# First full version: hand-synchronised windowed GQA attention plus tensor-train complex FFN with two post-layernorms, eight cores in data parallel

A Trainium2 kernel in raw Bass for eight cores, reviewed for correctness before it was run.

## The reference

~~~python
import numpy as np
import jax
import jax.numpy as jnp
def _softmax(x, axis=-1):
    return jax.nn.softmax(x, axis=axis)
def _gelu(x):
    return jax.nn.gelu(x, approximate=True)
def _silu(x):
    return jax.nn.silu(x)
def _sigmoid(x):
    return jax.nn.sigmoid(x)
def _layernorm(x, axis=-1, eps=1e-5):
    m = jnp.mean(x, axis=axis, keepdims=True)
    v = jnp.var(x, axis=axis, keepdims=True)
    return (x - m) / jnp.sqrt(v + eps)
def _scatter_add(tgt, idx, src, axis=0):
    return tgt.at[idx].add(src)
def _segment_sum(src, seg, n):
    return jax.ops.segment_sum(src, seg, n)
kernel_name = 'mk_seq_postln_d1_jaxref_1024_7c282a'
def setup_inputs(seed: int = 0):
    np.random.seed(seed)
    _w = jnp.asarray
    def _L0_attn_setup():
        import jax, jax.numpy as jnp
        import numpy as np
        DIM = 1024
        NUM_HEADS = 16
        NUM_KV_HEADS = 2
        HEAD_DIM = DIM // NUM_HEADS
        REPEATS = NUM_HEADS // NUM_KV_HEADS
        WINDOW = 256
        HALF = WINDOW // 2
        BATCH, SEQ = (2, 2048)
        key = jax.random.key(seed)
        ks = jax.random.split(key, 9)
        sc = 1.0 / np.sqrt(DIM)
        return {'x': jax.random.normal(ks[0], (BATCH, SEQ, DIM), jnp.float32), 'Wq': jax.random.normal(ks[1], (DIM, NUM_HEADS * HEAD_DIM), jnp.float32) * sc, 'bq': jax.random.normal(ks[2], (NUM_HEADS * HEAD_DIM,), jnp.float32) * 0.01, 'Wk': jax.random.normal(ks[3], (DIM, NUM_KV_HEADS * HEAD_DIM), jnp.float32) * sc, 'bk': jax.random.normal(ks[4], (NUM_KV_HEADS * HEAD_DIM,), jnp.float32) * 0.01, 'Wv': jax.random.normal(ks[5], (DIM, NUM_KV_HEADS * HEAD_DIM), jnp.float32) * sc, 'bv': jax.random.normal(ks[6], (NUM_KV_HEADS * HEAD_DIM,), jnp.float32) * 0.01, 'Wo': jax.random.normal(ks[7], (DIM, DIM), jnp.float32) * sc, 'bo': jax.random.normal(ks[8], (DIM,), jnp.float32) * 0.01}
    _L0_attn_in = _L0_attn_setup()
    def _L0_ffn_setup():
        import jax, jax.numpy as jnp
        import numpy as np
        OUT_FEATURES = 512
        IN_FEATURES = 512
        def _unfold_tt(G1, G2):
            W = jnp.einsum('abcd,cefg->abefdg', G1, G2)
            return W.reshape(OUT_FEATURES, IN_FEATURES)
        key = jax.random.key(seed)
        ks = jax.random.split(key, 5)
        std = np.sqrt(2.0 / IN_FEATURES).astype(np.float32)
        x = jax.random.normal(ks[0], (8, 4096, 2 * IN_FEATURES), dtype=jnp.float32)
        G1_R = jax.random.uniform(ks[1], (1, 32, 4, 32), jnp.float32, -std, std)
        G2_R = jax.random.uniform(ks[2], (4, 16, 1, 16), jnp.float32, -std, std)
        G1_I = jax.random.uniform(ks[3], (1, 32, 4, 32), jnp.float32, -std, std)
        G2_I = jax.random.uniform(ks[4], (4, 16, 1, 16), jnp.float32, -std, std)
        bias_real = jnp.zeros((OUT_FEATURES,), jnp.float32)
        bias_imag = jnp.zeros((OUT_FEATURES,), jnp.float32)
        return {'x': x, 'G1_R': G1_R, 'G2_R': G2_R, 'G1_I': G1_I, 'G2_I': G2_I, 'bias_real': bias_real, 'bias_imag': bias_imag}
    _L0_ffn_in = _L0_ffn_setup()
    _d = {
        "L0_attn_x": _L0_attn_in["x"],
        "L0_attn_Wq": _L0_attn_in["Wq"],
        "L0_attn_bq": _L0_attn_in["bq"],
        "L0_attn_Wk": _L0_attn_in["Wk"],
        "L0_attn_bk": _L0_attn_in["bk"],
        "L0_attn_Wv": _L0_attn_in["Wv"],
        "L0_attn_bv": _L0_attn_in["bv"],
        "L0_attn_Wo": _L0_attn_in["Wo"],
        "L0_attn_bo": _L0_attn_in["bo"],
        "L0_ffn_G1_R": _L0_ffn_in["G1_R"],
        "L0_ffn_G2_R": _L0_ffn_in["G2_R"],
        "L0_ffn_G1_I": _L0_ffn_in["G1_I"],
        "L0_ffn_G2_I": _L0_ffn_in["G2_I"],
        "L0_ffn_bias_real": _L0_ffn_in["bias_real"],
        "L0_ffn_bias_imag": _L0_ffn_in["bias_imag"],
    }
    _x0 = _d["L0_attn_x"]
    _d["L0_attn_x"] = jax.random.normal(jax.random.fold_in(jax.random.key(seed), 1), (16, 2048, 1024), dtype=_x0.dtype)
    del _x0
    return _d
def reference(L0_attn_x, L0_attn_Wq, L0_attn_bq, L0_attn_Wk, L0_attn_bk, L0_attn_Wv, L0_attn_bv, L0_attn_Wo, L0_attn_bo, L0_ffn_G1_R, L0_ffn_G2_R, L0_ffn_G1_I, L0_ffn_G2_I, L0_ffn_bias_real, L0_ffn_bias_imag):
    def _L0_attn_ref(x, Wq, bq, Wk, bk, Wv, bv, Wo, bo):
        import jax, jax.numpy as jnp
        import numpy as np
        DIM = 1024
        NUM_HEADS = 16
        NUM_KV_HEADS = 2
        HEAD_DIM = DIM // NUM_HEADS
        REPEATS = NUM_HEADS // NUM_KV_HEADS
        WINDOW = 256
        HALF = WINDOW // 2
        BATCH, SEQ = (2, 2048)
        b, s, _ = x.shape
        q = (x @ Wq + bq).reshape(b, s, NUM_HEADS, HEAD_DIM).transpose(0, 2, 1, 3)
        k = (x @ Wk + bk).reshape(b, s, NUM_KV_HEADS, HEAD_DIM).transpose(0, 2, 1, 3)
        v = (x @ Wv + bv).reshape(b, s, NUM_KV_HEADS, HEAD_DIM).transpose(0, 2, 1, 3)
        kp = jnp.pad(k, ((0, 0), (0, 0), (HALF, HALF), (0, 0)))
        vp = jnp.pad(v, ((0, 0), (0, 0), (HALF, HALF), (0, 0)))
        idx = jnp.arange(s)[:, None] + jnp.arange(WINDOW)[None, :]
        k_win = kp[:, :, idx]
        v_win = vp[:, :, idx]
        qg = q.reshape(b, NUM_KV_HEADS, REPEATS, s, HEAD_DIM)
        scores = jnp.einsum('bgrsd,bgswd->bgrsw', qg, k_win)
        probs = jax.nn.softmax(scores, axis=-1)
        out = jnp.einsum('bgrsw,bgswd->bgrsd', probs, v_win)
        out = out.reshape(b, NUM_HEADS, s, HEAD_DIM).transpose(0, 2, 1, 3).reshape(b, s, DIM)
        return out @ Wo + bo
    def _L0_ffn_ref(x, G1_R, G2_R, G1_I, G2_I, bias_real, bias_imag):
        import jax, jax.numpy as jnp
        import numpy as np
        OUT_FEATURES = 512
        IN_FEATURES = 512
        def _unfold_tt(G1, G2):
            W = jnp.einsum('abcd,cefg->abefdg', G1, G2)
            return W.reshape(OUT_FEATURES, IN_FEATURES)
        W_real = _unfold_tt(G1_R, G2_R)
        W_imag = _unfold_tt(G1_I, G2_I)
        x_real, x_imag = jnp.split(x, 2, axis=-1)
        out_real = x_real @ W_real.T - x_imag @ W_imag.T + bias_real
        out_imag = x_real @ W_imag.T + x_imag @ W_real.T + bias_imag
        return jnp.concatenate([out_real, out_imag], axis=-1)
    x = L0_attn_x
    x = _layernorm(x + _L0_attn_ref(x, L0_attn_Wq, L0_attn_bq, L0_attn_Wk, L0_attn_bk, L0_attn_Wv, L0_attn_bv, L0_attn_Wo, L0_attn_bo), axis=-1)
    x = _layernorm(x + _L0_ffn_ref(x, L0_ffn_G1_R, L0_ffn_G2_R, L0_ffn_G1_I, L0_ffn_G2_I, L0_ffn_bias_real, L0_ffn_bias_imag), axis=-1)
    return x
~~~

## The kernel

A first version; none has passed the check yet.

Each core takes two sequences of the batch and runs the whole layer in one software pipeline over 32 row tiles: projections, sliding-window attention, output projection, layernorm, complex FFN and the second layernorm. Matmuls are bf16 with fp32 accumulation. The softmax uses a constant shift and gets its denominator from a ones column beside V. All projection results rotate through three PSUM banks, and `wlist`/`tlist` fix the order of use, from which the semaphore thresholds are derived. The FFN weights are unfolded on chip from the tensor-train cores.

~~~python
import numpy as np
import ml_dtypes
import concourse.bass as bass
import concourse.mybir as mybir
from concourse.ap import AP
from concourse.bass_utils import run_bass_kernel_spmd
F32 = mybir.dt.float32
BF16 = mybir.dt.bfloat16
AF = mybir.ActivationFunctionType
ALU = mybir.AluOpType
D = 1024
NT = 32
SEQT = 16
NG = 8
EPS = 1e-5
SHIFT = -32.0
KTW = 18 * 128
VBW = 18 * 130
PAIRS = [(0, 0), (0, 1), (2, 0), (2, 1), (1, 0), (1, 1)]
EXPOS = {0: 0, 2: 2048, 1: 4096}
def build_nc():
    nc = bass.Bass("TRN2", target_bir_lowering=False)
    def dram_in(name, shape, dt=F32):
        return nc.dram_tensor(name, shape, dt, kind="ExternalInput").ap()
    x_d = dram_in("x", [NT * 128, D])
    wq_d = dram_in("wq", [D, D])
    bq_d = dram_in("bq", [128, 8])
    wk_d = dram_in("wk", [D, 128])
    bk_d = dram_in("bk", [128, 1])
    wv_d = dram_in("wv", [D, 128])
    bv_d = dram_in("bv", [128])
    wo_d = dram_in("wo", [D, D])
    bo_d = dram_in("bo", [D])
    g1_d = [dram_in("g1r", [128, 32]), dram_in("g1i", [128, 32])]
    g2_d = [dram_in("g2r", [4, 256]), dram_in("g2i", [4, 256])]
    beta_d = dram_in("beta", [D])
    ident_d = dram_in("ident", [128, 128], BF16)
    mask_d = dram_in("mask", [128, 256], BF16)
    dmask_d = dram_in("dmask", [128, 512], BF16)
    y_d = nc.dram_tensor("y", [NT * 128, D], F32, kind="ExternalOutput").ap()
    def sb(name, cols, dt):
        return nc.alloc_sbuf_tensor(name, [128, cols], dt).ap()
    wq_sb = sb("wq_sb", 8192, BF16)
    wo_sb = sb("wo_sb", 8192, BF16)
    wk_sb = sb("wk_sb", 1024, BF16)
    wv_sb = sb("wv_sb", 1024, BF16)
    wrt = sb("wrt", 2048, BF16)
    wit = sb("wit", 2048, BF16)
    witn = sb("witn", 2048, BF16)
    x_bf = sb("x_bf", 4 * D, BF16)
    XT = sb("XT", 2 * 4096, BF16)
    QT = sb("QT", 2 * 4096, BF16)
    KT = sb("KT", 2 * KTW, BF16)
    VB = sb("VB", 2 * VBW, BF16)
    EX = sb("EX", 2 * 6144, BF16)
    attn = sb("attn", 2 * D, BF16)
    attnT = sb("attnT", 2 * D, BF16)
    xr = sb("xr", 4 * D, F32)
    x1 = sb("x1", 2 * D, BF16)
    x1T = sb("x1T", 2 * D, BF16)
    xb = sb("xb", 4 * D, F32)
    Rrec = sb("Rrec", 16, F32)
    st1 = sb("st1", 12, F32)
    st2 = sb("st2", 12, F32)
    mv1 = sb("mv1", 4, F32)
    mv2 = sb("mv2", 4, F32)
    ln1 = sb("ln1", 2, F32)
    ln2 = sb("ln2", 2, F32)
    rs1 = sb("rs1", 2, F32)
    rs2 = sb("rs2", 2, F32)
    bq_sb = sb("bq_sb", 8, F32)
    bk_sb = sb("bk_sb", 1, F32)
    bv_b = sb("bv_b", 128, F32)
    bo_b = sb("bo_b", D, F32)
    beta_b = sb("beta_b", D, F32)
    shift = sb("shift", 1, F32)
    eps = sb("eps", 1, F32)
    ident = sb("ident_s", 128, BF16)
    mask = sb("mask_s", 256, BF16)
    dmask = sb("dmask_s", 512, BF16)
    g1b = sb("g1b", 64, BF16)
    g2b = sb("g2b", 512, BF16)
    gexp = sb("gexp", 8192, BF16)
    pS = nc.alloc_psum_tensor("pS", [128, 1024], F32).ap()
    pA = nc.alloc_psum_tensor("pA", [128, 1024], F32).ap()
    pT = nc.alloc_psum_tensor("pT", [128, 1024], BF16).ap()
    pW = [nc.alloc_psum_tensor(f"pW{i}", [128, 512], F32).ap() for i in range(3)]
    def ap(base, offset, dims):
        return AP(base.tensor, offset, dims)
    def sem(name):
        return nc.alloc_semaphore(name)
    d_const = sem("d_const")
    d_gates = sem("d_gates")
    d_wkv = sem("d_wkv")
    d_wq = [sem("d_wq0"), sem("d_wq1")]
    d_wo = sem("d_wo")
    d_xbf = [sem(f"d_xbf{i}") for i in range(4)]
    d_xr = [sem(f"d_xr{i}") for i in range(4)]
    d_y = [sem(f"d_y{i}") for i in range(4)]
    pe_w = sem("pe_w")
    pe_t = sem("pe_t")
    pe_s = sem("pe_s")
    pe_a = sem("pe_a")
    act_w = sem("act_w")
    act_e = sem("act_e")
    act_ln = sem("act_ln")
    act_r1 = sem("act_r1")
    act_r2 = sem("act_r2")
    dve_i = sem("dve_i")
    dve_g = sem("dve_g")
    dve_w = sem("dve_w")
    dve_t = sem("dve_t")
    dve_m = sem("dve_m")
    dve_n = sem("dve_n")
    dve_rc = sem("dve_rc")
    dve_st = sem("dve_st")
    dve_v1 = sem("dve_v1")
    dve_v2 = sem("dve_v2")
    dve_x1 = sem("dve_x1")
    dve_o = sem("dve_o")
    gp_i = sem("gp_i")
    gp_r = sem("gp_r")
    gp_b = sem("gp_b")
    wlist = [("G", n) for n in range(8)]
    wlist += [("K", 0), ("V", 0)] + [("Q", n) for n in range(8)]
    tlist = [("X", n) for n in range(8)]
    for i in range(NT + 2):
        g, j = i // 4, i % 4
        qkv = g + 1 < NG
        if qkv:
            wlist.append(("Q", (g + 1) * 8 + 2 * j))
        if 0 <= i - 2:
            tlist.append(("1", i - 2))
        if qkv:
            wlist.append(("Q", (g + 1) * 8 + 2 * j + 1))
        if 0 <= i - 1 < NT:
            tlist.append(("A", i - 1))
        if 0 <= i - 2:
            wlist += [("F", 2 * (i - 2)), ("F", 2 * (i - 2) + 1)]
        if 0 <= i - 1 < NT:
            wlist += [("O", 2 * (i - 1)), ("O", 2 * (i - 1) + 1)]
        if qkv:
            if j == 0:
                wlist.append(("K", g + 1))
            wlist.append(("V", (g + 1) * 4 + j))
        if i + 8 < NT:
            tlist.append(("X", i + 8))
    wpos = {u: n for n, u in enumerate(wlist)}
    tpos = {u: n for n, u in enumerate(tlist)}
    by_act = ("G", "Q", "K")
    wempty = []
    n_act = n_dve = 0
    for u in wlist:
        if u[0] in by_act:
            n_act += 1
            wempty.append((act_w, n_act))
        else:
            n_dve += 1
            wempty.append((dve_w, n_dve))
    def emptied(u):
        return wempty[wpos[u]]
    def vready(t):
        return emptied(("V", 0 if t < 4 else t))
    def bank(u):
        return pW[wpos[u] % 3]
    with nc.Block() as blk:
        @blk.sync
        def _(sp):
            sp.dma_start(ident, ident_d).then_inc(d_const, 16)
            sp.dma_start(mask, mask_d).then_inc(d_const, 16)
            sp.dma_start(dmask, dmask_d).then_inc(d_const, 16)
            sp.dma_start(bq_sb, bq_d).then_inc(d_const, 16)
            sp.dma_start(bk_sb, bk_d).then_inc(d_const, 16)
            sp.dma_start(bv_b, ap(bv_d, 0, [[0, 128], [1, 128]])).then_inc(d_const, 16)
            sp.dma_start(bo_b, ap(bo_d, 0, [[0, 128], [1, D]])).then_inc(d_const, 16)
            sp.dma_start(beta_b, ap(beta_d, 0, [[0, 128], [1, D]])).then_inc(d_const, 16)
            for t in range(4):
                sp.dma_start(xr[:, t * D:(t + 1) * D], x_d[t * 128:(t + 1) * 128, :]).then_inc(d_xr[t], 16)
            for r in range(NT):
                t = r + 4
                if t < NT:
                    sp.wait_ge(dve_x1, r + 1)
                    sp.dma_start(xr[:, t % 4 * D:(t % 4 + 1) * D],
                                 x_d[t * 128:(t + 1) * 128, :]).then_inc(d_xr[t % 4], 16)
                sp.wait_ge(dve_o, r + 1)
                sp.dma_start(y_d[r * 128:(r + 1) * 128, :],
                             xb[:, r % 4 * D:(r % 4 + 1) * D]).then_inc(d_y[r % 4], 16)
            for s in range(4):
                sp.wait_ge(d_y[s], NT // 4 * 16)
        @blk.gpsimd
        def _(gp):
            for m in range(2):
                gp.dma_start(g1b[:, m * 32:(m + 1) * 32], g1_d[m]).then_inc(d_gates, 16)
                gp.dma_start(g2b[:, m * 256:(m + 1) * 256],
                             ap(g2_d[m], 0, [[256, 4], [0, 32], [1, 256]])).then_inc(d_gates, 16)
            def load_x(t):
                gp.dma_start(x_bf[:, t % 4 * D:(t % 4 + 1) * D],
                             x_d[t * 128:(t + 1) * 128, :]).then_inc(d_xbf[t % 4], 16)
            for t in range(4):
                load_x(t)
            gp.dma_start(ap(wk_sb, 0, [[1024, 128], [128, 8], [1, 128]]),
                         ap(wk_d, 0, [[128, 128], [128 * 128, 8], [1, 128]])).then_inc(d_wkv, 16)
            gp.dma_start(ap(wv_sb, 0, [[1024, 128], [128, 8], [1, 128]]),
                         ap(wv_d, 0, [[128, 128], [128 * 128, 8], [1, 128]])).then_inc(d_wkv, 16)
            for h in range(2):
                for c in range(8):
                    gp.dma_start(wq_sb[:, c * 1024 + h * 512:c * 1024 + (h + 1) * 512],
                                 wq_d[c * 128:(c + 1) * 128, h * 512:(h + 1) * 512]).then_inc(d_wq[h], 16)
            gp.memset(KT[:, 0:128], 0.0)
            gp.memset(KT[:, 17 * 128:19 * 128], 0.0)
            gp.memset(KT[:, 35 * 128:36 * 128], 0.0).then_inc(gp_i, 1)
            for t in range(4, 8):
                gp.wait_ge(pe_t, tpos[("X", t - 4)] + 1)
                load_x(t)
            for c in range(8):
                gp.dma_start(wo_sb[:, c * 1024:(c + 1) * 1024], wo_d[c * 128:(c + 1) * 128, :]).then_inc(d_wo, 16)
            for t in range(8, 12):
                gp.wait_ge(pe_t, tpos[("X", t - 4)] + 1)
                load_x(t)
            gp.wait_ge(d_const, 8 * 16)
            for i in range(NT + 2):
                t = i + 11
                if 12 <= t < NT:
                    gp.wait_ge(pe_t, tpos[("X", t - 4)] + 1)
                    load_x(t)
                if i < NT:
                    gp.wait_ge(d_xr[i % 4], (i // 4 + 1) * 16)
                    gp.tensor_tensor(xr[:, i % 4 * D:(i % 4 + 1) * D], xr[:, i % 4 * D:(i % 4 + 1) * D],
                                     bo_b, ALU.add).then_inc(gp_r, 1)
                r = i - 2
                if r >= 0:
                    gp.wait_ge(dve_x1, r + 1)
                    if r >= 4:
                        gp.wait_ge(d_y[r % 4], r // 4 * 16)
                    gp.tensor_tensor(xb[:, r % 4 * D:(r % 4 + 1) * D], x1[:, r % 2 * D:(r % 2 + 1) * D],
                                     beta_b, ALU.add).then_inc(gp_b, 1)
        @blk.tensor
        def _(pe):
            def take_w(u):
                n = wpos[u]
                if n >= 3:
                    pe.wait_ge(*wempty[n - 3])
                return pW[n % 3]
            def take_t(u):
                n = tpos[u]
                if n >= 1:
                    pe.wait_ge(dve_t, n)
            def gates(n):
                m, dc = n // 4, n % 4
                if dc == 0:
                    pe.wait_ge(dve_g, m + 1)
                p = take_w(("G", n))
                for e in range(16):
                    i = pe.matmul(p[:, e * 32:(e + 1) * 32],
                                  gexp[:, e * 512 + dc * 128:e * 512 + (dc + 1) * 128],
                                  g1b[:, m * 32:(m + 1) * 32], start=True, stop=True)
                i.then_inc(pe_w, 1)
            def xt(t):
                pe.wait_ge(d_xbf[t % 4], (t // 4 + 1) * 16)
                take_t(("X", t))
                for c in range(8):
                    i = pe.transpose(pT[:, c * 128:(c + 1) * 128],
                                     x_bf[:, t % 4 * D + c * 128:t % 4 * D + (c + 1) * 128], ident)
                i.then_inc(pe_t, 1)
            def rhs_x(g, c):
                return ap(XT, g % 2 * 4096 + c * 128, [[8192, 128], [1024, 4], [1, 128]])
            def k_proj(g):
                p = take_w(("K", g))
                for c in range(8):
                    i = pe.matmul(p, wk_sb[:, c * 128:(c + 1) * 128], rhs_x(g, c), start=c == 0, stop=c == 7)
                i.then_inc(pe_w, 1)
            def v_tile(p, col, t):
                for c in range(8):
                    i = pe.matmul(p[:, col:col + 128],
                                  XT[:, t // 4 % 2 * 4096 + t % 4 * 1024 + c * 128:
                                     t // 4 % 2 * 4096 + t % 4 * 1024 + (c + 1) * 128],
                                  wv_sb[:, c * 128:(c + 1) * 128], start=c == 0, stop=c == 7)
                return i
            def q_proj(n):
                g, t = n // 8, n % 8
                p = take_w(("Q", n))
                for c in range(8):
                    i = pe.matmul(p, wq_sb[:, c * 1024 + t * 128:c * 1024 + (t + 1) * 128], rhs_x(g, c),
                                  start=c == 0, stop=c == 7)
                i.then_inc(pe_w, 1)
            def scores(s, k):
                c, pair = PAIRS[k]
                n = 6 * s + k
                if n >= 1:
                    pe.wait_ge(act_e, n)
                b, sl = s // SEQT, s % SEQT
                for gq in range(2):
                    i = pe.matmul(pS[:, gq * 512:(gq + 1) * 512],
                                  KT[64 * gq:64 * gq + 64, b * KTW + (sl + c) * 128:b * KTW + (sl + c + 1) * 128],
                                  ap(QT, 64 * gq * 8192 + s // 4 % 2 * 4096 + pair * 2048 + s % 4 * 128,
                                     [[8192, 64], [512, 4], [1, 128]]),
                                  start=True, stop=True, tile_position=(64 * gq, 0))
                i.then_inc(pe_s, 1)
            def av(p, pair):
                b, sl = p // SEQT, p % SEQT
                if pair == 0:
                    pe.wait_ge(dve_m, 2 * p + 2)
                    pe.wait_ge(act_e, 6 * p + 6)
                    pe.wait_ge(*vready(min(p + 1, b * SEQT + SEQT - 1)))
                if 2 * p + pair >= 1:
                    pe.wait_ge(dve_n, 2 * p + pair)
                for gq in range(2):
                    for c in range(3):
                        for hh in range(4):
                            e0 = p % 2 * 6144 + EXPOS[c] + pair * 1024 + gq * 512 + hh * 128
                            v0 = b * VBW + (sl + c) * 130 + gq * 65
                            i = pe.matmul(pA[:, gq * 512 + hh * 65:gq * 512 + (hh + 1) * 65],
                                          EX[:, e0:e0 + 128], VB[:, v0:v0 + 65],
                                          start=c == 0 and hh == 0, stop=c == 2 and hh == 3)
                i.then_inc(pe_a, 1)
            def attn_t(p):
                pe.wait_ge(dve_n, 2 * p + 2)
                take_t(("A", p))
                for c in range(8):
                    i = pe.transpose(pT[:, c * 128:(c + 1) * 128],
                                     attn[:, p % 2 * D + c * 128:p % 2 * D + (c + 1) * 128], ident)
                i.then_inc(pe_t, 1)
            def x1_t(r):
                pe.wait_ge(dve_x1, r + 1)
                take_t(("1", r))
                for c in range(8):
                    i = pe.transpose(pT[:, c * 128:(c + 1) * 128],
                                     x1[:, r % 2 * D + c * 128:r % 2 * D + (c + 1) * 128], ident)
                i.then_inc(pe_t, 1)
            def ffn(r, half):
                if half == 0:
                    pe.wait_ge(dve_t, tpos[("1", r)] + 1)
                    if r == 0:
                        pe.wait_ge(*emptied(("G", 7)))
                        pe.wait_ge(dve_g, 6)
                p = take_w(("F", 2 * r + half))
                for c in range(8):
                    if half == 0:
                        w = wrt if c < 4 else witn
                    else:
                        w = wit if c < 4 else wrt
                    i = pe.matmul(p, x1T[:, r % 2 * D + c * 128:r % 2 * D + (c + 1) * 128],
                                  w[:, c % 4 * 512:(c % 4 + 1) * 512], start=c == 0, stop=c == 7)
                i.then_inc(pe_w, 1)
            def wo(p, half):
                if half == 0:
                    pe.wait_ge(dve_t, tpos[("A", p)] + 1)
                    if p == 0:
                        pe.wait_ge(d_wo, 8 * 16)
                ps = take_w(("O", 2 * p + half))
                for c in range(8):
                    i = pe.matmul(ps, attnT[:, p % 2 * D + c * 128:p % 2 * D + (c + 1) * 128],
                                  wo_sb[:, c * 1024 + half * 512:c * 1024 + (half + 1) * 512],
                                  start=c == 0, stop=c == 7)
                i.then_inc(pe_w, 1)
            pe.wait_ge(d_gates, 4 * 16)
            for n in range(8):
                gates(n)
            pe.wait_ge(d_const, 8 * 16)
            for t in range(4):
                xt(t)
            pe.wait_ge(d_wkv, 2 * 16)
            pe.wait_ge(dve_t, tpos[("X", 3)] + 1)
            k_proj(0)
            p = take_w(("V", 0))
            for t in range(4):
                i = v_tile(p, t * 128, t)
            i.then_inc(pe_w, 1)
            for t in range(4, 8):
                xt(t)
            for n in range(8):
                if n % 4 == 0:
                    pe.wait_ge(d_wq[n // 4], 8 * 16)
                q_proj(n)
            pe.wait_ge(dve_i, 1)
            pe.wait_ge(gp_i, 1)
            for s in range(NT + 2):
                p, r = s - 1, s - 2
                g, j = s // 4, s % 4
                qkv = g + 1 < NG
                if s < NT:
                    if j == 0:
                        pe.wait_ge(*emptied(("Q", g * 8 + 7)))
                    if s == 0 or j == 3 and s + 1 < NT:
                        pe.wait_ge(*emptied(("K", (s + 1) // 4)))
                    scores(s, 0)
                if 0 <= p < NT:
                    av(p, 0)
                if qkv:
                    if j == 0:
                        pe.wait_ge(dve_t, tpos[("X", (g + 1) * 4 + 3)] + 1)
                    q_proj((g + 1) * 8 + 2 * j)
                if s < NT:
                    scores(s, 1)
                if 0 <= p < NT:
                    av(p, 1)
                if r >= 0:
                    x1_t(r)
                if qkv:
                    q_proj((g + 1) * 8 + 2 * j + 1)
                if s < NT:
                    scores(s, 2)
                if 0 <= p < NT:
                    attn_t(p)
                if r >= 0:
                    ffn(r, 0)
                if s < NT:
                    scores(s, 3)
                if r >= 0:
                    ffn(r, 1)
                if s < NT:
                    scores(s, 4)
                if 0 <= p < NT:
                    wo(p, 0)
                if s < NT:
                    scores(s, 5)
                if 0 <= p < NT:
                    wo(p, 1)
                if qkv:
                    if j == 0:
                        k_proj(g + 1)
                    t = (g + 1) * 4 + j
                    v_tile(take_w(("V", t)), 0, t).then_inc(pe_w, 1)
                if s + 8 < NT:
                    xt(s + 8)
        @blk.scalar
        def _(act):
            def q_out(n):
                g, t = n // 8, n % 8
                act.wait_ge(pe_w, wpos[("Q", n)] + 1)
                if t == 0 and g >= 2:
                    act.wait_ge(pe_s, 6 * 4 * (g - 1))
                act.activation(QT[:, g % 2 * 4096 + t * 512:g % 2 * 4096 + (t + 1) * 512], bank(("Q", n)),
                               AF.Identity, bias=bq_sb[:, t:t + 1]).then_inc(act_w, 1)
            def k_out(g):
                act.wait_ge(pe_w, wpos[("K", g)] + 1)
                k0 = g // 4 * KTW + (g % 4 * 4 + 1) * 128
                act.activation(KT[:, k0:k0 + 512], bank(("K", g)), AF.Identity, bias=bk_sb).then_inc(act_w, 1)
            def ex(s, k):
                c, pair = PAIRS[k]
                act.wait_ge(pe_s, 6 * s + k + 1)
                if k == 0 and s >= 2:
                    act.wait_ge(pe_a, 2 * (s - 1))
                e0 = s % 2 * 6144 + EXPOS[c] + pair * 1024
                act.activation(EX[:, e0:e0 + 1024], pS, AF.Exp, bias=shift).then_inc(act_e, 1)
            def rstd(r, done, mv, ln, rs, out, n):
                act.wait_ge(done, r + 1)
                act.activation(ln[:, r % 2:r % 2 + 1], mv[:, r % 2 * 2 + 1:r % 2 * 2 + 2], AF.Ln,
                               bias=eps).then_inc(act_ln, 1)
                act.wait_ge(act_ln, n)
                act.activation(rs[:, r % 2:r % 2 + 1], ln[:, r % 2:r % 2 + 1], AF.Exp,
                               scale=-0.5).then_inc(out, 1)
            act.wait_ge(d_const, 8 * 16)
            act.wait_ge(dve_i, 1)
            for n in range(8):
                m, dc = n // 4, n % 4
                act.wait_ge(pe_w, wpos[("G", n)] + 1)
                dst = wrt if m == 0 else wit
                act.activation(ap(dst, dc * 512, [[2048, 128], [16, 32], [1, 16]]),
                               ap(bank(("G", n)), 0, [[512, 128], [1, 32], [32, 16]]),
                               AF.Copy).then_inc(act_w, 1)
            k_out(0)
            for n in range(8):
                q_out(n)
            n_ln = 0
            for s in range(NT + 2):
                p, r = s - 1, s - 2
                g, j = s // 4, s % 4
                qkv = g + 1 < NG
                if r >= 0:
                    n_ln += 1
                    rstd(r, dve_v1, mv1, ln1, rs1, act_r1, n_ln)
                if s < NT:
                    ex(s, 0)
                if qkv:
                    q_out((g + 1) * 8 + 2 * j)
                if s < NT:
                    ex(s, 1)
                if qkv:
                    q_out((g + 1) * 8 + 2 * j + 1)
                if s < NT:
                    ex(s, 2)
                    ex(s, 3)
                    ex(s, 4)
                if r >= 0:
                    n_ln += 1
                    rstd(r, dve_v2, mv2, ln2, rs2, act_r2, n_ln)
                if s < NT:
                    ex(s, 5)
                if qkv and j == 0:
                    k_out(g + 1)
        @blk.vector
        def _(v):
            n_st = 0
            def gate_products(m):
                v.wait_ge(d_gates, 4 * 16)
                v.wait_ge(d_const, 8 * 16)
                if m == 1:
                    v.wait_ge(pe_w, wpos[("G", 3)] + 1)
                v.tensor_tensor(ap(gexp, 0, [[8192, 128], [512, 16], [16, 32], [1, 16]]),
                                ap(g2b, m * 256, [[512, 128], [16, 16], [0, 32], [1, 16]]),
                                ap(dmask, 0, [[512, 128], [0, 16], [16, 32], [1, 16]]),
                                ALU.mult).then_inc(dve_g, 1)
            def x_out(t):
                v.wait_ge(pe_t, tpos[("X", t)] + 1)
                x0 = t // 4 % 2 * 4096 + t % 4 * 1024
                v.tensor_copy(XT[:, x0:x0 + 1024], pT).then_inc(dve_t, 1)
            def v_out(t, n):
                u = ("V", t)
                v.wait_ge(pe_w, wpos[u] + 1)
                v0 = t // SEQT * VBW + (t % SEQT + 1) * 130
                p = bank(u)
                v.tensor_tensor(ap(VB, v0, [[2 * VBW, 128], [130, n], [65, 2], [1, 64]]),
                                ap(p, 0, [[512, 128], [128, n], [64, 2], [1, 64]]),
                                ap(bv_b, 0, [[128, 128], [0, n], [64, 2], [1, 64]]),
                                ALU.add).then_inc(dve_w, 1)
            def masked(s, k):
                v.wait_ge(act_e, 6 * s + 2 * k + 2)
                e = ap(EX, s % 2 * 6144 + 2048 * k, [[2 * 6144, 128], [128, 16], [1, 128]])
                v.tensor_tensor(e, e, ap(mask, k * 128, [[256, 128], [0, 16], [1, 128]]),
                                ALU.mult).then_inc(dve_m, 1)
            def norm(p, pair):
                n = 2 * p + pair + 1
                v.wait_ge(pe_a, n)
                rec = Rrec[:, pair * 8:(pair + 1) * 8]
                v.reciprocal(ap(Rrec, pair * 8, [[16, 128], [4, 2], [1, 4]]),
                             ap(pA, 64, [[1024, 128], [512, 2], [65, 4]])).then_inc(dve_rc, 1)
                v.wait_ge(dve_rc, n)
                v.tensor_tensor(ap(attn, p % 2 * D + pair * 256, [[2 * D, 128], [512, 2], [64, 4], [1, 64]]),
                                ap(pA, 0, [[1024, 128], [512, 2], [65, 4], [1, 64]]),
                                ap(Rrec, pair * 8, [[16, 128], [4, 2], [1, 4], [0, 64]]),
                                ALU.mult).then_inc(dve_n, 1)
            def t_out(u, dst, slot):
                v.wait_ge(pe_t, tpos[u] + 1)
                v.tensor_copy(dst[:, slot * D:(slot + 1) * D], pT).then_inc(dve_t, 1)
            def residual(u, buf, slot, half, ready, n):
                if half == 0:
                    v.wait_ge(ready, n)
                v.wait_ge(pe_w, wpos[u] + 1)
                b0 = slot * D + half * 512
                v.tensor_tensor(buf[:, b0:b0 + 512], bank(u), buf[:, b0:b0 + 512], ALU.add).then_inc(dve_w, 1)
            def stats(u, buf, slot, half, st, par):
                v.wait_ge(*emptied(u))
                b0 = slot * D + half * 512
                return v.bn_stats(st[:, par * 6 + half * 6:par * 6 + half * 6 + 6]
                                  if False else st[:, half * 6:(half + 1) * 6], buf[:, b0:b0 + 512])
            def aggregate(st, mv, r, done):
                v.bn_aggr(mv[:, r % 2 * 2:r % 2 * 2 + 2], st[:, 0:12]).then_inc(done, 1)
            v.memset(shift, SHIFT)
            v.memset(eps, EPS)
            v.memset(VB, 0.0).then_inc(dve_i, 1)
            gate_products(0)
            gate_products(1)
            v.wait_ge(dve_i, 1)
            v.memset(ap(VB, 64, [[2 * VBW, 128], [65, 72]]), 1.0).then_inc(dve_i, 1)
            for dc in range(4):
                v.wait_ge(*emptied(("G", 4 + dc)))
                v.tensor_scalar(witn[:, dc * 512:(dc + 1) * 512], wit[:, dc * 512:(dc + 1) * 512],
                                -1.0, None, ALU.mult).then_inc(dve_g, 1)
            for t in range(4):
                x_out(t)
            v_out(0, 4)
            for t in range(4, 8):
                x_out(t)
            for s in range(NT + 2):
                p, r = s - 1, s - 2
                g, j = s // 4, s % 4
                if r >= 0:
                    residual(("O", 2 * r + 1), xr, r % 4, 1, None, 0)
                    stats(("O", 2 * r + 1), xr, r % 4, 1, st1, 0).then_inc(dve_st, 1)
                    n_st += 1
                    v.wait_ge(dve_st, n_st)
                    aggregate(st1, mv1, r, dve_v1)
                if 0 <= p < NT:
                    norm(p, 0)
                if r >= 0:
                    v.wait_ge(act_r1, r + 1)
                    if r >= 2:
                        v.wait_ge(gp_b, r - 1)
                    v.tensor_scalar(x1[:, r % 2 * D:(r % 2 + 1) * D], xr[:, r % 4 * D:(r % 4 + 1) * D],
                                    mv1[:, r % 2 * 2:r % 2 * 2 + 1], rs1[:, r % 2:r % 2 + 1],
                                    ALU.subtract, ALU.mult).then_inc(dve_x1, 1)
                if s < NT:
                    masked(s, 0)
                if 0 <= p < NT:
                    norm(p, 1)
                if r >= 0:
                    t_out(("1", r), x1T, r % 2)
                if 0 <= p < NT:
                    t_out(("A", p), attnT, p % 2)
                if r >= 0:
                    residual(("F", 2 * r), xb, r % 4, 0, gp_b, r + 1)
                    stats(("F", 2 * r), xb, r % 4, 0, st2, 0)
                if s < NT:
                    masked(s, 1)
                if r >= 0:
                    residual(("F", 2 * r + 1), xb, r % 4, 1, None, 0)
                    stats(("F", 2 * r + 1), xb, r % 4, 1, st2, 0).then_inc(dve_st, 1)
                    n_st += 1
                    v.wait_ge(dve_st, n_st)
                    aggregate(st2, mv2, r, dve_v2)
                if 0 <= p < NT:
                    residual(("O", 2 * p), xr, p % 4, 0, gp_r, p + 1)
                    stats(("O", 2 * p), xr, p % 4, 0, st1, 0)
                if r >= 0:
                    v.wait_ge(act_r2, r + 1)
                    v.tensor_scalar(xb[:, r % 4 * D:(r % 4 + 1) * D], xb[:, r % 4 * D:(r % 4 + 1) * D],
                                    mv2[:, r % 2 * 2:r % 2 * 2 + 1], rs2[:, r % 2:r % 2 + 1],
                                    ALU.subtract, ALU.mult).then_inc(dve_o, 1)
                if g + 1 < NG:
                    v_out((g + 1) * 4 + j, 1)
                if s + 8 < NT:
                    x_out(s + 8)
    return nc
def _consts():
    bf = ml_dtypes.bfloat16
    p = np.arange(128)
    f = np.arange(128)
    left = (p[:, None] >= f[None, :]).astype(np.float32)
    dmask = ((p[:, None] % 32) == (np.arange(512)[None, :] // 16)).astype(np.float32)
    return dict(ident=np.eye(128, dtype=np.float32).astype(bf),
                mask=np.concatenate([left, 1.0 - left], axis=1).astype(bf),
                dmask=dmask.astype(bf))
def _in_maps(L0_attn_x, L0_attn_Wq, L0_attn_bq, L0_attn_Wk, L0_attn_bk,
             L0_attn_Wv, L0_attn_bv, L0_attn_Wo, L0_attn_bo,
             L0_ffn_G1_R, L0_ffn_G2_R, L0_ffn_G1_I, L0_ffn_G2_I,
             L0_ffn_bias_real, L0_ffn_bias_imag):
    def arr(a):
        return np.asarray(a, dtype=np.float32)
    def con(a):
        return np.ascontiguousarray(a)
    x = con(arr(L0_attn_x))
    perm = np.concatenate([np.concatenate([np.arange(64 * t, 64 * t + 64),
                                           np.arange(512 + 64 * t, 512 + 64 * t + 64)])
                           for t in range(8)])
    shared = dict(
        wq=con(arr(L0_attn_Wq)[:, perm]), bq=con(arr(L0_attn_bq)[perm].reshape(8, 128).T),
        wk=con(arr(L0_attn_Wk)), bk=con(arr(L0_attn_bk).reshape(128, 1)),
        wv=con(arr(L0_attn_Wv)), bv=con(arr(L0_attn_bv)),
        wo=con(arr(L0_attn_Wo)), bo=con(arr(L0_attn_bo)),
        g1r=con(arr(L0_ffn_G1_R).reshape(32, 128).T), g1i=con(arr(L0_ffn_G1_I).reshape(32, 128).T),
        g2r=con(arr(L0_ffn_G2_R).reshape(4, 256)), g2i=con(arr(L0_ffn_G2_I).reshape(4, 256)),
        beta=con(np.concatenate([arr(L0_ffn_bias_real), arr(L0_ffn_bias_imag)])),
        **_consts())
    return [dict(x=con(x[2 * c:2 * c + 2].reshape(4096, 1024)), **shared) for c in range(8)]
def kernel(**inputs):
    nc = build_nc()
    in_maps = _in_maps(**inputs)
    res = run_bass_kernel_spmd(nc, in_maps, core_ids=list(range(8)))
    out = np.concatenate([r["y"].reshape(2, 2048, 1024) for r in res.results], axis=0)
    return out
~~~

## The check

The check is the build for the chip, then a run in the instruction-level simulator with its race detector on. The run must end, and the outputs must be finite and agree with the reference within bounds. The ways it can end:

A. it passes
B. a data race: two accesses to the same memory (SBUF, PSUM or DRAM) that nothing orders, a PSUM bank conflict among them
C. a semaphore race: a wait that different increments can meet, or an increment or clear that is not ordered with a wait and can change what the wait sees
D. deadlock or hang: instructions wait on each other for ever, whether the build finds the cycle, the simulator stops, or the run times out
E. NaN or inf turns up in an output or on the way
F. wrong values: finite, but they differ from the reference by more than the check allows
G. a read of memory that was never written or still holds another tile's data, or an access out of bounds
H. the build refuses the kernel: no space, an operand or instruction that the hardware rules do not allow, or a check of the builder such as low-precision accumulation
I. the chip stops the program with an error

## The review, before the run

**Rotating banks `pW` (least trust).** `wempty` gives each unit a threshold on `act_w` or `dve_w` by its place in `wlist`. That is only right if each engine evacuates its units in `wlist` order.
- ACT does: G, K0, Q0–7, then Q, Q, K per step.
- DVE does not. `wlist` orders a step as F, F, `O 2p`, `O 2p+1`, (K), V. The vector loop evacuates `O 2p`, then calls `v_out((g + 1) * 4 + j, 1)`. It takes `O 2p+1` only at the top of the next step, through `residual(("O", 2 * r + 1), ...)`.

In numbers, `wlist` gives V0=1, V4=2, O0=3, O1=4, V5=5. DVE increments in the order V0=1, V4=2, O0=3, V5=4, O1=5. So `emptied(("O", 1))` is `(dve_w, 4)`, and V5 meets it. The swap recurs at every step from 1 to 27. Two things follow.

1. At step 2, `stats(("O", 1), ...)` waits for `dve_w >= 4`, which already holds. `bn_stats` then reads `xr` columns 512–1023 straight after the residual add that writes them, with no effective wait. The Trainium skill's VectorE page says a same-engine read after write is not made safe by the drain. The code waits at its other such places (`dve_rc`, `dve_st`, `act_ln`).

2. When the step has `j == 0`, K sits between O and V. At step 4, O7 is unit 46, K2 47 and V8 48. Step 5's first Q is unit 49, in the same bank as 46 (`49 % 3 == 46 % 3 == 1`). `take_w` waits for `dve_w >= 19`. DVE reaches 19 with V8, and reads O7 only as its 20th. Before that Q, PE has waited only for DVE work of step 4 or earlier. `x1_t`, which would imply O7 was read, comes later in the PE step. A `start=True` matmul into `pW[1]` is therefore unordered against DVE's read.

For other `j`, the third unit after O' is the second Q (after step 27 the second F), behind `x1_t`, so PE is covered there. V thresholds come out one too late, which is harmless.

**Transpose bank `pT`.** PE and DVE both follow `tlist` ("1", "A", X). Safe.

**`pS`/`EX`.** Scores wait for `act_e >= 6s+k`. EX reuse waits for `pe_a >= 2(s-1)`, which covers both pairs of tile s-2. Masks wait for 6s+2 and 6s+4. Safe.

**`pA`.** Each group waits for `dve_n`. One start per bank clears its bits, and heads 1–3 overwrite on clear bits. Safe.

**QT, KT, XT.** QT reuse waits for `24(g-1)` score groups. KT pads wait for `gp_i`. XT reuse is covered by PE order before `xt(s+8)`. Safe.

**`xr`, `xb`, `x1`, `x_bf`.** Each reload waits for its last reader (`dve_x1`, `d_y`, `gp_b`, `pe_t`). Each DMA slot has its own semaphore and is consumed before the next increment. Safe.

**Deadlock.** Walking one step across PE, ACT, DVE and Pool finds no cycle. The tail steps 32 and 33 are consistent.

**Initial values.** VB is zeroed, then the ones are written after `dve_i`. PE and ACT wait only for `dve_i >= 1`. The ones reach PE through later DVE increments, given in-order completion.

**Space.** SBUF is about 210.7 KB against about 208 KiB (about 212,800 bytes) usable, so it fits narrowly. PSUM is 2+2+1+3 = 8 banks.

**Operands.** DVE patterns have at most three free dimensions, and there is never a second PSUM input. The `g2b` DMA pairs a `[4,32,256]` source with a `[128,256]` destination. The element counts agree; a strict shape check would refuse it.

**Layout and numerics.** The `perm` head pairing, window masks, padded keys counted with score 0, tensor-train unfold and complex signs match the reference. Scores have a standard deviation near 8, so the shift of -32 keeps exp in range. bf16 error looks tolerable.

Chances: A 4, B 83, C 2, D 2, E 1, F 2, G 1, H 5, I 0.
Forecast: B.

## The result

The version failed with a data race.

~~~text
RaceCondition: Single-core race (core 0)
READ(xr) without proper synchronization with prior op WRITE(xr) which is DVE instruction #35, but this READ is only synchronized with DVE instructions through #33.
Prior Instruction I-6895 : DVE TensorTensor out=[dt.float32@xr_set+512:[[4096, 128], [1, 512]]] in=[dt.float32@pW1_set:[[512, 128], [1, 512]], dt.float32@xr_set+512:[[4096, 128], [1, 512]]] op=AluOpType.add  update:S[dve_w]++1
Current Instruction I-6897 : DVE BNStats out=[dt.float32@st1_set+6:[[12, 128], [1, 6]]] in=[dt.float32@xr_set+512:[[4096, 128], [1, 512]]]  update:S[dve_st]++1
~~~

## The repair

A later version passed the same check. Against the failing version:

~~~diff
--- before.py
+++ after.py
@@ -539,11 +539,10 @@
                 v.wait_ge(pe_w, wpos[u] + 1)
                 b0 = slot * D + half * 512
                 v.tensor_tensor(buf[:, b0:b0 + 512], bank(u), buf[:, b0:b0 + 512], ALU.add).then_inc(dve_w, 1)
-            def stats(u, buf, slot, half, st, par):
+            def stats(u, buf, slot, half, st):
                 v.wait_ge(*emptied(u))
                 b0 = slot * D + half * 512
-                return v.bn_stats(st[:, par * 6 + half * 6:par * 6 + half * 6 + 6]
-                                  if False else st[:, half * 6:(half + 1) * 6], buf[:, b0:b0 + 512])
+                return v.bn_stats(st[:, half * 6:(half + 1) * 6], buf[:, b0:b0 + 512])
             def aggregate(st, mv, r, done):
                 v.bn_aggr(mv[:, r % 2 * 2:r % 2 * 2 + 2], st[:, 0:12]).then_inc(done, 1)
             v.memset(shift, SHIFT)
@@ -565,12 +564,6 @@
             for s in range(NT + 2):
                 p, r = s - 1, s - 2
                 g, j = s // 4, s % 4
-                if r >= 0:
-                    residual(("O", 2 * r + 1), xr, r % 4, 1, None, 0)
-                    stats(("O", 2 * r + 1), xr, r % 4, 1, st1, 0).then_inc(dve_st, 1)
-                    n_st += 1
-                    v.wait_ge(dve_st, n_st)
-                    aggregate(st1, mv1, r, dve_v1)
                 if 0 <= p < NT:
                     norm(p, 0)
                 if r >= 0:
@@ -590,23 +583,29 @@
                     t_out(("A", p), attnT, p % 2)
                 if r >= 0:
                     residual(("F", 2 * r), xb, r % 4, 0, gp_b, r + 1)
-                    stats(("F", 2 * r), xb, r % 4, 0, st2, 0)
+                    stats(("F", 2 * r), xb, r % 4, 0, st2)
                 if s < NT:
                     masked(s, 1)
                 if r >= 0:
                     residual(("F", 2 * r + 1), xb, r % 4, 1, None, 0)
-                    stats(("F", 2 * r + 1), xb, r % 4, 1, st2, 0).then_inc(dve_st, 1)
+                    stats(("F", 2 * r + 1), xb, r % 4, 1, st2).then_inc(dve_st, 1)
                     n_st += 1
                     v.wait_ge(dve_st, n_st)
                     aggregate(st2, mv2, r, dve_v2)
                 if 0 <= p < NT:
                     residual(("O", 2 * p), xr, p % 4, 0, gp_r, p + 1)
-                    stats(("O", 2 * p), xr, p % 4, 0, st1, 0)
+                    stats(("O", 2 * p), xr, p % 4, 0, st1)
                 if r >= 0:
                     v.wait_ge(act_r2, r + 1)
                     v.tensor_scalar(xb[:, r % 4 * D:(r % 4 + 1) * D], xb[:, r % 4 * D:(r % 4 + 1) * D],
                                     mv2[:, r % 2 * 2:r % 2 * 2 + 1], rs2[:, r % 2:r % 2 + 1],
                                     ALU.subtract, ALU.mult).then_inc(dve_o, 1)
+                if 0 <= p < NT:
+                    residual(("O", 2 * p + 1), xr, p % 4, 1, None, 0)
+                    stats(("O", 2 * p + 1), xr, p % 4, 1, st1).then_inc(dve_st, 1)
+                    n_st += 1
+                    v.wait_ge(dve_st, n_st)
+                    aggregate(st1, mv1, p, dve_v1)
                 if g + 1 < NG:
                     v_out((g + 1) * 4 + j, 1)
                 if s + 8 < NT:
~~~

## Which parts matter

Each of these was run through the same check:

- only the part of the repair at lines 568 to 573 (from `if r >= 0:`) of the failing version: deadlocked ("DeadlockException: Deadlock detected! / simulate(): machine quiescent with 5 timeline(s) still parked — deadlock: /   core 0 I-1015: parked on SemWait { wait: SyncWait { sync_type: semaphore, id: 123, ant_name: Some("act_e"), wait_mode: sem_ge_imm, wait_value: Some(13), wait_reg: None }, receive_overhead_ns: 12 }")
- the repair without its part at lines 610 to 610 (from `if g + 1 < NG:`) of the failing version: deadlocked ("DeadlockException: Deadlock detected! / simulate(): machine quiescent with 5 timeline(s) still parked — deadlock: /   core 0 I-1015: parked on SemWait { wait: SyncWait { sync_type: semaphore, id: 123, ant_name: Some("act_e"), wait_mode: sem_ge_imm, wait_value: Some(13), wait_reg: None }, receive_overhead_ns: 12 }")

## Why

**The fault.** `wempty` counts DVE units in `wlist` order, and `emptied(u)` is correct only if the vector engine raises `dve_w` in that order. `wlist` appends `("O", 2 * (i - 1)), ("O", 2 * (i - 1) + 1)` before `("V", (g + 1) * 4 + j)`. The vector loop instead ran `residual(("O", 2 * p), ...)` and then `v_out((g + 1) * 4 + j, 1)`. It left the odd half for the top of the next step, in `residual(("O", 2 * r + 1), ...)`.

**The numbers.** `wlist` gives V0=1, V4=2, O0=3, O1=4, V5=5. The engine raises V0=1, V4=2, O0=3, V5=4, O1=5. `stats(("O", 1), ...)` therefore waits for `dve_w >= 4`, which V5 already met, and `bn_stats` reads `xr` with no wait on the add just before it.

The tool's numbers agree when DVE instructions are counted from 1, waits left out:
- Start-up takes 1 to 19: memsets and gate products 1–6, `witn` 7–10, `x_out` 11–14, `v_out` 15, `x_out` 16–19.
- Step 0 is 20–23, with V4 at 22.
- Step 1 is 24–34, with O0's add at 31, its `bn_stats` at 32, V5 at 33 and `x_out` at 34.
- Step 2 opens with O1's add, #35, and then its `bn_stats`.

The message says the write is #35 and that the read is synchronised through #33, which is V5. Column offset 512 is slot 0, half 1. O1 is unit 25 and `25 % 3` is 1, so its bank is `pW1`, as printed.

**What removes it.** The repair deletes the block at the top of the step and inserts the same work, for tile `p`, just before `v_out`. The engine then evacuates F, F, O 2p, O 2p+1, V, which is `wlist` order. O1 raises `dve_w` to 4 itself, so the existing wait orders the read after the write. This is a cure: no new wait was added, and the old ones now mean what they were meant to.

It also removes a second consequence of the same swap, by reading. O7 is unit 46 with threshold 19. Before the repair V8 raised `dve_w` to 19 and O7 raised it to 20, so step 5's first Q (unit 49, same bank) could overwrite O7 before DVE read it. The check stopped at the first race, so this one was not run.

**The partial runs.** Deleting the block without inserting it deadlocks, and so does the full repair minus the insertion. They print the same wait, `act_e` at 13. Only `scores` can ask for 13, with s=2 and k=1; `masked` asks for even values and `av` for multiples of 6.
- On PE, `scores(2, 0)`, `av(1, 0)` and a `q_proj` come first, and then `scores(2, 1)` parks.
- The 13th exp is `ex(2, 0)`. On ACT it stands behind `rstd(0, dve_v1, ...)`, which waits for `dve_v1 >= 1`.
- Only `aggregate(st1, mv1, ..., dve_v1)` raises `dve_v1`, and that call went with the deleted block.

So PE waits for ACT, and ACT waits for an increment that no remaining instruction makes. The other parked timelines are not printed. These runs show that the deletion needs the insertion; the insertion without the deletion was not run, and neither run tests the order by itself.

**Unrelated lines.** Dropping `par` and the `if False` expression changes nothing, since the old code always chose `st[:, half * 6:(half + 1) * 6]`. The second partial run kept this cleanup and still deadlocked. The move without the cleanup was not run.

## On a chip

The Trainium skill's "VectorE: DVE Perf Modes" page says the drain does not make a same-engine read after write safe, but the cases it measured are a per-partition scalar and the tail of a tile; for a 512-column read from the first column, nothing shown says whether stale data would appear. The bank reuse found by reading the code is the graver risk: the PSUM page reports that a matmul write overlapping a VectorE read of the same bank and quadrant raises an error and mostly returns wrong data, but no run above shows that overlap.

## The review in hindsight

The review was right in letter, cause and place. The deciding step was to write the `dve_w` increments in the vector loop's own order beside the order in `wlist`: "DVE increments in the order V0=1, V4=2, O0=3, V5=4, O1=5." From that it named step 2, `stats(("O", 1), ...)` and the exact half of `xr` that the tool then reported.

It went on from the wrong threshold to everything that uses it, and so found the bank overwrite at steps with `j == 0` by counting units 46 to 49. The run neither confirmed nor refuted that, because the check stopped earlier; by the code the count holds.

Its remaining doubts, the narrow SBUF fit and the `g2b` DMA with differing shapes, did not stop the repaired version, which passed with both unchanged. No real flaw in the argument is visible.

## What to carry to other kernels

Where semaphore thresholds are computed from a list, write each engine's increments in the order of its own loop and compare them with that list, above all where one unit's work is deferred to the next trip. A count on a shared semaphore says how many units are done, not which, so a swapped pair can let a wait pass on the wrong unit. When such work is moved, carry every increment along with it: the runs that deleted the block without inserting it elsewhere lost the `dve_v1` increments and deadlocked.
